# A change to a kernel

A Trainium2 kernel in raw Bass. Each change is traced through the code before it is run; then its result is given, and at the end why.

## The inputs

From the reference program:

~~~python
kernel_name = 'mk_early_fusion_d1_tok_img768_r4_8b5317'
~~~

The reference program's inputs, by name, type and shape:

~~~text
x: float32 [32, 3, 224, 224]
txt: float32 [32, 128, 192]
L0_tok_pl_w: float32 [192, 3, 16, 16]
L0_tok_pl_b: float32 [192]
L0_tok_pl_dw: float32 [192, 1, 3, 3]
L0_tok_pl_pw: float32 [192, 192, 1, 1]
L0_tok_pl_pwb: float32 [192]
L0_tok_pg_w1: float32 [192, 768, 1, 1]
L0_tok_pg_b1: float32 [192]
L0_tok_pg_dw: float32 [192, 1, 3, 3]
L0_tok_pg_pw: float32 [192, 192, 1, 1]
L0_tok_pg_pwb: float32 [192]
L0_tok_pg_w2: float32 [192, 192, 1, 1]
L0_tok_pg_b2: float32 [192]
L0_tok_alpha: float32 [1, 192, 1, 1]
L0_tok_f1_dw: float32 [192, 1, 3, 3]
L0_tok_f1_pw: float32 [192, 192, 1, 1]
L0_tok_f1_pwb: float32 [192]
L0_tok_f2_dw: float32 [192, 1, 3, 3]
L0_tok_f2_pw: float32 [192, 192, 1, 1]
L0_tok_f2_pwb: float32 [192]
L0_tok_f3_dw: float32 [192, 1, 3, 3]
L0_tok_f3_pw: float32 [192, 192, 1, 1]
L0_tok_f3_pwb: float32 [192]
L0_tok_ln_g: float32 [192]
L0_tok_ln_b: float32 [192]
L0_tok_cls: float32 [1, 1, 192]
L0_attn_qw1: float32 [192, 192]
L0_attn_qb1: float32 [192]
L0_attn_qw2: float32 [192, 192]
L0_attn_qb2: float32 [192]
L0_attn_kw1: float32 [192, 192]
L0_attn_kb1: float32 [192]
L0_attn_kw2: float32 [192, 192]
L0_attn_kb2: float32 [192]
L0_attn_vw1: float32 [192, 192]
L0_attn_vb1: float32 [192]
L0_attn_vw2: float32 [192, 192]
L0_attn_vb2: float32 [192]
L0_attn_ln_w: float32 [192]
L0_attn_ln_b: float32 [192]
L0_ffn_w_in: float32 [1024, 192]
L0_ffn_g_in: float32 [192]
L0_ffn_w_out: float32 [192, 512]
L0_ffn_g_out: float32 [512]
~~~

## The kernel

This version passes the check below. Parts that the changes do not touch are left out, as marked.

~~~python
import concourse.bass as bass
from concourse import mybir
from contextlib import ExitStack
F32 = mybir.dt.float32
BF16 = mybir.dt.bfloat16
F16 = mybir.dt.float16
ALU = mybir.AluOpType
ACT = mybir.ActivationFunctionType
AXX = mybir.AxisListType.X
P = 128
D = 192
DB = D - P
IMAGES, SIDE, PATCH, CHANNELS = 32, 14, 16, 3
PAIRS = IMAGES // 2
N_PATCH = SIDE * SIDE
N_TXT = 128
T = 1 + N_PATCH + N_TXT
TILES = 3
ROWS = [P, P, T - 2 * P]
# ... lines 20 to 22 left out
SPAN = 64
# ... lines 24 to 30 left out
PW_ = SIDE + 2
PAD_A = (2 * SIDE + 3) * PW_
PAD_B = PW_ * PW_
# ... lines 34 to 51 left out
PW_G, PW_W2, PW_L = range(3)
# ... lines 53 to 64 stand in the diff
    with ctx:
        def sb(name, shape, dt=F32):
            return ctx.enter_context(nc.sbuf_tensor(name, shape, dt))
        def sem(name):
            return ctx.enter_context(nc.semaphore(name))
# ... lines 70 to 89 left out
        c_ws = sb("c_ws", [P, 10])
        x_sb = sb("x_sb", [P, KC, 2 * N_PATCH])
        padA = [sb(f"padA{i}", [P, PAD_A]) for i in range(3)]
        padB = [sb(f"padB{i}", [P, PAD_B]) for i in range(3)]
# ... lines 94 to 101 left out
        mv_tok = sb("mv_tok", [P, 4, 2])
        rs_tok, nm_tok = sb("rs_tok", [P, 4]), sb("nm_tok", [P, 4])
        h_sb = sb("h_sb", [P, NT, D])
# ... lines 105 to 110 left out
        v_sb = sb("v_sb", [P, TILES, 2, D])
        sc0 = sb("sc0", [P, 2, 2 * P])
        sc1 = sb("sc1", [P, 2, P + ROWS[2]])
        sc2 = sb("sc2", [P, 2, ROWS[2]])
        y_sb = sb("y_sb", [P, NT, D])
        st_a = sb("st_a", [P, NT, 6])
        mv_a = sb("mv_a", [P, NT, 2])
        rs_a, nm_a = sb("rs_a", [P, NT]), sb("nm_a", [P, NT])
        st_y = sb("st_y", [P, NT, 6])
        mv_y = sb("mv_y", [P, NT, 2])
        rs_y, nm_y = sb("rs_y", [P, NT]), sb("nm_y", [P, NT])
        h2 = [sb(f"h2_{i}", [P, NT, D]) for i in range(2)]
# ... lines 123 to 128 stand in the diff
        th = sb("th", [P, HID])
# ... lines 130 to 135 left out
        s2 = sb("s2", [P, 8])
        dq2 = [sb(f"dq2_{i}", [P, 1]) for i in range(2)]
        o_sb = [sb(f"o_sb{i}", [P, D]) for i in range(2)]
# ... lines 139 to 143 left out
        pF = pGT[:, 2 * P:2 * P + D]
        s_early = sem("s_early")
        s_cst = sem("s_cst")
        s_zero = sem("s_zero")
        s_gate = sem("s_gate")
        s_abs = sem("s_abs")
        s_abs2 = sem("s_abs2")
        s_wq = sem("s_wq")
        s_fold = sem("s_fold")
        s_foldev = sem("s_foldev")
        x_loaded = sem("x_loaded")
        emb_full, emb_out = sem("emb_full"), sem("emb_out")
        e_tap, h_tap = sem("e_tap"), sem("h_tap")
        e_mul, h_mul = sem("e_mul"), sem("h_mul")
        e_sum, h_sum = sem("e_sum"), sem("h_sum")
        e_pw, h_pw = sem("e_pw"), sem("h_pw")
        g_act, glob_saved, loc_saved, f1_act = sem("g_act"), sem("glob_saved"), sem("loc_saved"), sem("f1_act")
        h_mixed, r_added = sem("h_mixed"), sem("r_added")
        z_step = sem("z_step")
        z_aff = sem("z_aff")
        tok_h, cls_put, txt_loaded = sem("tok_h"), sem("cls_put"), sem("txt_loaded")
        ln1 = sem("ln1")
        hb_done = sem("hb_done")
        stats_seen = sem("stats_seen")
        x_normed, y_normed, z_normed = sem("x_normed"), sem("y_normed"), sem("z_normed")
        at_full = sem("at_full")
        at_act = sem("at_act")
        v_ready, sc_masked = sem("v_ready"), sem("sc_masked")
        a6 = sem("a6")
        y_scaled, h2_ready = sem("y_scaled"), sem("h2_ready")
        f1s = sem("f1s")
        f_tr1, f_xq, f_in, f_th, f_y = sem("f_tr1"), sem("f_xq"), sem("f_in"), sem("f_th"), sem("f_y")
        f_ss, f_yg, f_s2, f_tr2, f_yq = sem("f_ss"), sem("f_yg"), sem("f_s2"), sem("f_tr2"), sem("f_yq")
        f_o, f_out = sem("f_o"), sem("f_out")
        rs_z, rs_1, rs_o, rs_f, rr_f, rr_h = (sem(x) for x in ("rs_z", "rs_1", "rs_o", "rs_f", "rr_f", "rr_h"))
# ... lines 179 to 184 stand in the diff
        def colB(name, lo=0, hi=P):
            i = 2 * VECTORS.index(name) + 1
            return c_col[lo:hi, i:i + 1]
# ... lines 188 to 192 left out
        def inner_A(t, img):
            lo = (1 + img * (SIDE + 1)) * PW_
            return t[:, lo:lo + SIDE * PW_].rearrange("p (r c) -> p r c", c=PW_)[:, :, 1:1 + SIDE]
        def inner_B(t, lo=0, hi=P):
# ... lines 197 to 199 left out
        def tap_view(t, rows, k):
            lo = (k // 3) * PW_
# ... lines 202 to 205 left out
            return ap.unsqueeze(1).to_broadcast([ap.shape[0], n, D])
# ... lines 207 to 212 stand in the diff
            if layer < F1_:
# ... lines 214 to 228 left out
                  (w_f3[:], f3w), (w_v2[:], v2w), (c_gout[:], gout), (c_mask[:], mask), (c_id[:], ident)]
# ... lines 230 to 236 stand in the diff
        N_ZERO = len(FILL)
        def all_turns(turn):
            for it in range(PAIRS + DEPTH - 1):
                turn(it, it % 2, [0 <= it - k < PAIRS for k in range(DEPTH)])
        block = ctx.enter_context(nc.Block())
        @block.sync
        def _(sp):
            def load_x(pair):
                if not first(pair):
# ... lines 246 to 255 stand in the diff
                    sp.wait_ge(hb_done, b)
                for img in range(2):
                    sp.dma_start(h_sb[ROWS[2]:P, img * TILES + 1, :],
                                 txt[b * 2 + img, 0:P - ROWS[2], :]).then_inc(txt_loaded, 16)
                    sp.dma_start(h_sb[0:ROWS[2], img * TILES + 2, :],
                                 txt[b * 2 + img, P - ROWS[2]:N_TXT, :]).then_inc(txt_loaded, 16)
            def load_cls(b):
                sp.wait_ge(tok_h, (b + 1) * 2)
# ... lines 264 to 269 stand in the diff
                    if not first(it):
                        load_x(it)
                if on[5]:
                    store(it - 5, 1)
# ... lines 274 to 280 stand in the diff
            for dst, src in EARLY:
                sp.dma_start(dst, src).then_inc(s_early, 16)
            load_x(0)
            for dst, src in CONSTS:
                sp.dma_start(dst, src).then_inc(s_cst, 16)
# ... lines 286 to 292 stand in the diff
            def square(i, chunks, dstA, dstB, n, after):
# ... lines 294 to 366 left out
            def scores(a, img):
# ... lines 368 to 370 left out
                at = 0
# ... lines 372 to 378 left out
            def mixed_values(a, i):
# ... lines 380 to 385 left out
                for j, (img, t) in enumerate(parts):
# ... lines 387 to 389 left out
                    elif t == 1:
                        mm(dst, sc1[:, img, 0:P], v_sb[:, 1, img, :], start=True, stop=False)
                        done = mm(dst, sc0[:, img, P:2 * P], v_sb[:, 0, img, :], start=False, stop=True)
                    else:
                        mm(dst, sc2[0:n2, img, :], v_sb[0:n2, 2, img, :], start=True, stop=False)
# ... lines 395 to 438 stand in the diff
            def layer_ready(pair, layer):
# ... lines 440 to 469 left out
            def layer_F3(b, img):
# ... lines 471 to 474 left out
                for t, m in ((0, P), (1, ROWS[2])):
                    lo = t * P
# ... lines 477 to 480 left out
            def weight_totals():
                pe.wait_ge(s_zero, N_ZERO)
                pe.wait_ge(s_abs, 3)
                mm(pGT[:, 0:3], c_ones[:, :], c_ws[:, 0:3], start=True, stop=True).then_inc(s_abs2, 1)
            def turn(it, par, on):
                if on[6]:
                    rounded_hidden_transposes(it - 6, 4)
                if on[4]:
                    mlp_wide(it - 4, "qw2", U_Q2, hq)
                if on[6]:
                    ffn_out(it - 6, 4)
                if on[1]:
                    embed_chunk(it - 1, EMB_GA, range(2, 4))
                if on[5]:
                    rounded_token_transposes(it - 5, 0)
                if on[4]:
                    mlp_half(it - 4, "qw2", U_Q2, hq)
                if on[5]:
                    ffn_in(it - 5, 0)
                if on[4]:
                    mlp_wide(it - 4, "kw2", U_K2, hk)
                if on[3]:
# ... lines 503 to 515 stand in the diff
                    rounded_token_transposes(it - 5, 1)
# ... lines 517 to 591 left out
                if on[5]:
                    ffn_out(it - 5, 3)
# ... lines 594 to 604 stand in the diff
                    layer_L(it - 1)
# ... lines 606 to 620 left out
        def _(act):
# ... lines 622 to 659 left out
            def mixed_values_out(a, i):
# ... lines 661 to 667 left out
                lo, hi = (img * TILES + t for img, t in parts)
# ... lines 669 to 714 left out
            def round_tokens(f, par, n):
# ... lines 716 to 750 stand in the diff
                for n, (scratch, w) in enumerate(((hb_sb, w_in32[:, 0, :]), (w_g, w_in32[:, 1, :]),
                                                  (h2[0], w_out32[:].rearrange("p a b -> p (a b)")))):
                    go(scratch[:].rearrange("p a b -> p (a b)")[:, 0:w.shape[1]], w, ACT.Abs,
                       accum_out=c_ws[:, n:n + 1]).then_inc(s_abs, 1)
            def glob_out(it):
                base = it * 2 * PWS
                act.wait_ge(e_pw, base + 2 * PW_G + 1)
                go(g2A[:, :], pA[:, 0:2 * N_PATCH], ACT.Gelu, bias=colA("pg_pwb"))
                act.wait_ge(e_pw, base + 2 * PW_G + 2)
# ... lines 760 to 775 left out
            def f1_out(it):
                base = it * 2 * PWS
                act.wait_ge(h_pw, base + 2 * PW_F1 + 1)
# ... lines 779 to 782 left out
            def turn(it, par, on):
                odd = 1 - par
# ... lines 785 to 858 left out
                if on[5]:
                    mean_square(it - 5, 4, odd)
                if on[0]:
                    products(it, G_, range(5, 6))
# ... lines 863 to 869 stand in the diff
                    mlp_out(it - 3, U_V1, hv, "vb1", ACT.Gelu, 0)
                if on[2]:
# ... lines 872 to 878 stand in the diff
                if on[3]:
# ... lines 880 to 882 left out
                if on[5]:
                    round_hidden(it - 5, 4)
                if on[3]:
                    mlp_out(it - 3, U_V1, hv, "vb1", ACT.Gelu, 2)
# ... lines 887 to 893 stand in the diff
                if on[2]:
                    products(it - 2, F3_, range(6, 7))
# ... lines 896 to 908 left out
                if on[4]:
# ... lines 910 to 916 stand in the diff
                    mlp_out(it - 3, U_K2, k2, "kb2", ACT.Identity, 0)
# ... lines 918 to 927 left out
                    mlp_out(it - 3, U_K2, k2, "kb2", ACT.Identity, 1)
# ... lines 929 to 935 stand in the diff
                if on[3]:
                    mlp_out(it - 3, U_K2, k2, "kb2", ACT.Identity, 2)
# ... lines 938 to 944 stand in the diff
                if on[0]:
# ... lines 946 to 1000 left out
# ... lines 1001 to 1016 stand in the diff
                    v.tensor_scalar(mm_, mx, c2, Q_EPS, ALU.mult, ALU.max).then_inc(f_s2, 1)
# ... lines 1018 to 1024 stand in the diff
            def taps(pair, s, *ks):
                tap, base = taps_at(pair, s)
                pad, acc = padA[min(s, 2)], accA[ACC[s]][:, 1:1 + ROWS_A * SIDE]
                run = pAcc[:, 0:ROWS_A * SIDE]
                for k in ks:
                    if k == 0:
# ... lines 1031 to 1049 left out
                        v.tensor_scalar(grid(run), tap_view(pad, ROWS_A, k), tapcol(s, 0, k), None,
                                        ALU.mult).then_inc(tap, 1)
                    else:
                        dve.wait_ge(tap, base + k)
# ... lines 1054 to 1110 left out
            def input_stats(a):
# ... lines 1112 to 1119 left out
                v.tensor_scalar(rs_a[:, :], mv_a[:, :, 1], LN_EPS, None, ALU.add).then_inc(ln1, 1)
# ... lines 1121 to 1128 left out
            def output_stats(a):
# ... lines 1130 to 1136 left out
                v.tensor_scalar(nm_y[:, :], mv_y[:, :, 0], -1.0, None, ALU.mult)
                v.tensor_scalar(rs_y[:, :], mv_y[:, :, 1], LN_EPS, None, ALU.add).then_inc(a6, 1)
            def hidden_bn(f, par, tiles):
# ... lines 1140 to 1156 stand in the diff
                v.tensor_scalar(rs, mv_f[:, :, 1], LN_EPS, None, ALU.add).then_inc(f1s, 1)
            def token_gain(f, par, tiles):
# ... lines 1159 to 1176 stand in the diff
                dve.wait_ge(rs_f, f + 1)
                v.tensor_tensor(t1, mv_f[:, :, 1], rs, ALU.mult).then_inc(f1s, 1)
                dve.wait_ge(f1s, base + 6)
                v.tensor_tensor(ms, t1, rs, ALU.mult).then_inc(f1s, 1)
                dve.wait_ge(f1s, base + 7)
                v.tensor_scalar(rr, ms, RMS_EPS, None, ALU.add).then_inc(f1s, 1)
            def token_scale_3(f, par):
                rs, t1, ms, rr, c1, mx, mm_, inv, qs, hd, kk, ks = (sm[par][:, j, :] for j in range(12))
                count = [f * F1_STEPS + 8]
                def done(ins):
                    count[0] = count[0] + 1
                    ins.then_inc(f1s, 1)
                    dve.wait_ge(f1s, count[0])
# ... lines 1190 to 1192 left out
                done(v.tensor_scalar(mm_, t1, Q_EPS, None, ALU.max))
                done(v.reciprocal(inv, mm_))
                done(v.tensor_scalar(hd, mm_, c_ws[:, 8:9], None, ALU.mult))
                done(v.scalar_tensor_tensor(kk, hd, 2.0, hd, ALU.mult, ALU.mult))
# ... lines 1197 to 1219 stand in the diff
                m = ROWS[t]
                src = pT[(U_V2 + t) % 2][0:m, 0:2 * D].rearrange("p (i d) -> p i d", i=2)
                v.tensor_tensor(v_sb[0:m, t, :, :], src, wide(row("vb2", m), 2), ALU.add).then_inc(v_ready, 1)
            def scores_out(a, img):
# ... lines 1224 to 1228 left out
                v.tensor_tensor(sc2[0:n2, img, :], src[0:n2, SEAM + n1:SEAM + n1 + n2], c_mask[0:n2, 0:n2],
                                ALU.mult).then_inc(sc_masked, 1)
# ... lines 1231 to 1250 left out
            def turn(it, par, on):
                odd = 1 - par
# ... lines 1253 to 1255 left out
                if on[2]:
                    taps(it - 2, F2_, 0)
                    taps(it - 2, F2_, 1)
                if on[5]:
                    finished(it - 5, 1, odd)
                if on[2]:
                    taps(it - 2, F2_, 2)
                if on[5]:
                    hidden_round(0, it - 5, 2, odd)
                    hidden_round(1, it - 5, 2, odd)
# ... lines 1266 to 1284 left out
                if on[5]:
                    lifted(it - 5, 3)
                if on[1]:
                    taps(it - 1, L_, 0)
                    taps(it - 1, L_, 1)
                    taps(it - 1, L_, 2)
                    taps(it - 1, L_, 3)
# ... lines 1292 to 1303 stand in the diff
# ... lines 1304 to 1320 left out
                if on[4]:
                    token_gain(it - 4, par, range(0, 3))
                if on[2]:
                    add_loc(it - 2)
                    taps(it - 2, F3_, 0)
# ... lines 1326 to 1332 stand in the diff
                    if first(it - 1):
# ... lines 1334 to 1342 left out
                if on[2]:
# ... lines 1344 to 1355 stand in the diff
                    token_scale_3(it - 4, par)
                if on[2]:
                    taps(it - 2, F3_, 4)
                    taps(it - 2, F3_, 5)
                if on[5]:
                    finished(it - 5, 4, odd)
# ... lines 1362 to 1381 stand in the diff
                if on[4]:
                    gated(it - 4, 0)
# ... lines 1384 to 1393 left out
                if on[2]:
# ... lines 1395 to 1401 stand in the diff
                    hidden_round(0, it - 4, 0, par)
# ... lines 1403 to 1429 left out
                if on[0]:
                    taps(it, G_, 1)
                if on[4]:
                    hidden_round(0, it - 4, 1, par)
                    finished(it - 4, 0, par)
                if on[0]:
                    taps(it, G_, 2)
                if on[2]:
                    input_bn(it - 2, range(0, 3))
                if on[4]:
                    hidden_round(1, it - 4, 1, par)
# ... lines 1441 to 1487 left out
        def _(pool):
            g = nc.gpsimd
            def root(ap):
# ... lines 1491 to 1504 stand in the diff
                pr = prod[ACC[s] ^ 1]
                if j == 0:
                    pool.wait_ge(muls, made + 1)
                    g.tensor_tensor(pr[:, 0:2, :], pr[:, 0:2, :], pr[:, 2:4, :], ALU.add).then_inc(added, 1)
                elif j == 1:
                    pool.wait_ge(muls, made + 2)
                    g.tensor_tensor(pr[:, 4:6, :], pr[:, 4:6, :], pr[:, 6:8, :], ALU.add).then_inc(added, 1)
                elif j == 2:
                    pool.wait_ge(added, base + 2)
                    g.tensor_tensor(pr[:, 0:2, :], pr[:, 0:2, :], pr[:, 4:6, :], ALU.add).then_inc(added, 1)
                elif j == 3:
                    pool.wait_ge(added, base + 3)
                    g.tensor_tensor(pr[:, 0, :], pr[:, 0, :], pr[:, 1, :], ALU.add).then_inc(added, 1)
                else:
# ... lines 1519 to 1524 left out
                    pool.wait_ge(added, base + 4)
                    g.tensor_tensor(accB[ACC[s]][:, 1:1 + N_PATCH], pr[:, 0, :], pr[:, TAPS - 1, :],
                                    ALU.add).then_inc(added, 1)
            def center(rs, nm, at, after):
                root(rs[:, :]).then_inc(after, 1)
                pool.wait_ge(after, at)
                g.tensor_tensor(nm[:, :], nm[:, :], rs[:, :], ALU.mult).then_inc(after, 1)
# ... lines 1532 to 1537 left out
            def output_gain(f):
                pool.wait_ge(y_normed, (f + 1) * 2)
                g.tensor_tensor(y_sb[:, :, :], y_sb[:, :, :], wide(row("attn_ln_w"), NT),
                                ALU.mult).then_inc(y_scaled, 1)
# ... lines 1542 to 1548 stand in the diff
                pool.wait_ge(tok_h, (c + 1) * 2)
                pool.wait_ge(cls_put, (c + 1) * 32)
                pool.wait_ge(txt_loaded, (c + 1) * 64)
                if not first(c):
                    pool.wait_ge(h2_ready, c)
                g.tensor_tensor(hb_sb[:, :, :], h_sb[:, :, :], wide(row("attn_ln_b"), NT),
                                ALU.add).then_inc(hb_done, 1)
# ... lines 1556 to 1558 left out
            def first_root(f, par):
                pool.wait_ge(f1s, f * F1_STEPS + 3)
                root(sm[par][:, 0, :]).then_inc(rs_f, 1)
            def second_root(f, par):
                pool.wait_ge(f1s, f * F1_STEPS + 8)
                root(sm[par][:, 3, :]).then_inc(rr_f, 1)
            def token_gain(b, t):
                if first(b):
                    pool.wait_ge(s_cst, ALL_CONSTS)
                pool.wait_ge(z_normed, b + 1)
                m = (P, ROWS[2])[t]
                g.tensor_tensor(z_tok[0:m, t, :, :], z_tok[0:m, t, :, :], wide(row("ln_g", m), 2),
                                ALU.mult).then_inc(z_aff, 1)
# ... lines 1572 to 1579 left out
            def turn(it, par, on):
# ... lines 1581 to 1616 left out
                if on[5]:
                    hidden_scale(it - 5, 4)
                    hidden_root(it - 5, 4)
                if on[4]:
                    second_root(it - 4, par)
# ... lines 1622 to 1629 stand in the diff
                    sum_products(it - 2, F3_, 3)
# ... lines 1631 to 1739 left out
~~~

## The check

Each version is built for the chip and then run in the instruction-level simulator with its race detector on. The run must end, and the outputs must be finite and agree with the reference within bounds. A version can fail by a data race, a semaphore race, a deadlock, NaN or inf, wrong values, a read of memory that it has not written, or a refusal by the build. The simulator fills memory that was never written with NaN and refuses most reads of bytes that still belong to an earlier tile.

## Change 1, to the kernel above

~~~diff
--- before.py
+++ after.py
@@ -53,12 +53,28 @@
 PW_F1, PW_F2, PW_F3 = range(3)
 PWS = 3
 NT = 2 * TILES
+NF = NT - 1
+SPARE = ROWS[2] - SPAN
+LEFT = (11, PAIRS - 1)
 F1_STEPS, S2_STEPS, WQ_STEPS, GATE_STEPS = 16, 6, 14, 8
 DEPTH = 7
 def first(pair):
     return pair == 0
 def last(pair):
     return pair == PAIRS - 1
+def tiles_of(f):
+    return NF + (f in LEFT)
+def tile_no(f, n):
+    return f * NF + sum(x < f for x in LEFT) + n
+def left_rows(f):
+    return 2 * SPARE * (f - (LEFT[0] if f > LEFT[0] else -1))
+def rows_of(f, n):
+    return P if n < NF else left_rows(f)
+def stores_of(f, n):
+    return 1 if n not in (2, NF) else 2 if n == 2 else left_rows(f) // SPARE
+TILE_LIST = [(f, n) for f in range(PAIRS) for n in range(tiles_of(f))]
+def stores_before(g, parity):
+    return 16 * sum(stores_of(*TILE_LIST[i]) for i in range(parity, g, 2))
 def build(nc, xt, txt, cls, squares, f3w, v2w, plw, w1w, haar, cols, broads, gout, win, wout, mask,
           ident, out):
     ctx = ExitStack()
@@ -123,6 +139,7 @@
         st_f = sb("st_f", [P, NT, 6])
         mv_f = sb("mv_f", [P, NT, 2])
         sm = [sb(f"sm{i}", [P, 12, NT]) for i in range(2)]
+        left = [sb(f"left{i}", [P, D]) for i in range(2)]
         w_g = sb("w_g", [P, NT, D])
         r1 = sb("r1", [P, NT, 2 * P])
         xq = sb("xq", [P, 2, P], BF16)
@@ -179,6 +196,7 @@
         f_e = sem("f_e")
         r1_ready, r2_ready = sem("r1_ready"), sem("r2_ready")
         stored = [sem("stored0"), sem("stored1")]
+        taken, joined = sem("taken"), sem("joined")
         def colA(name):
             i = 2 * VECTORS.index(name)
             return c_col[:, i:i + 1]
@@ -207,6 +225,8 @@
         def low16(ap):
             h = ap.bitcast(F16)
             return h[:, 0:h.shape[1]:2]
+        def joint(f, par, n):
+            return h2[par][:, n, :] if n < NF else left[f > LEFT[0]][0:left_rows(f), :]
         def tok_cols(t):
             return slice(t * P, t * P + ROWS[t])
         def taps_at(pair, layer):
@@ -230,7 +250,7 @@
         ALL_EARLY, ALL_CONSTS = 16 * len(EARLY), 16 * len(CONSTS)
         Y_UNITS = ((U_Y, ((0, 0), (0, 1))), (U_Y + 1, ((0, 2), (1, 2))), (U_Y + 2, ((1, 0), (1, 1))))
         CELLS = [(img, t, (P, ROWS[2])[t]) for img in range(2) for t in range(2)]
-        FILL = [(t[:], 0.0) for t in (*padA, *padB, h_sb, y_sb, v_sb, sc2, mv_tok, mv_a, mv_y, mv_f, w_g)]
+        FILL = [(t[:], 0.0) for t in (*padA, *padB, *sm, h_sb, y_sb, v_sb, sc2, mv_tok, mv_a, mv_y, mv_f, w_g)]
         FILL += [(t[:, 0:1], 0.0) for t in (*accA, *accB)]
         FILL += [(c_mhalf[:], -0.5)]
         FILL += [(q2[:, 2:4, :], 0.0), (sc0[:, :, SEAM:2 * P], 0.0), (r1[:, :, D:2 * P], MAGIC_H), (c_ones[:], 1.0)]
@@ -246,10 +266,28 @@
                     sp.wait_ge(emb_full, pair * EMBS)
                 sp.dma_start(x_sb[:].rearrange("p k n -> p (k n)"), xt[pair]).then_inc(x_loaded, 16)
             def store(f, n):
-                img, t = n // TILES, n % TILES
-                sp.wait_ge(f_out, f * NT + n + 1)
-                sp.dma_start(out[f * 2 + img, tok_cols(t), :],
-                             o_sb[n % 2][0:ROWS[t], :]).then_inc(stored[n % 2], 16)
+                at = tile_no(f, n) % 2
+                sp.wait_ge(f_out, tile_no(f, n) + 1)
+                if n == NF:
+                    for i in range(left_rows(f) // SPARE):
+                        image = 2 * f + 2 - left_rows(f) // SPARE + i
+                        sp.dma_start(out[image, T - SPARE:T, :],
+                                     o_sb[at][i * SPARE:(i + 1) * SPARE, :]).then_inc(stored[at], 16)
+                elif n == 2:
+                    for img in range(2):
+                        sp.dma_start(out[f * 2 + img, 2 * P:T - SPARE, :],
+                                     o_sb[at][img * SPAN:(img + 1) * SPAN, :]).then_inc(stored[at], 16)
+                else:
+                    img, t = n // TILES, n % TILES
+                    sp.dma_start(out[f * 2 + img, tok_cols(t), :], o_sb[at][:, :]).then_inc(stored[at], 16)
+            def join(f, par):
+                sp.wait_ge(h2_ready, f + 1)
+                lo = left_rows(f) - 2 * SPARE
+                for img in range(2):
+                    sp.dma_start(left[f > LEFT[0]][lo + img * SPARE:lo + (img + 1) * SPARE, :],
+                                 h2[par][SPAN:ROWS[2], 2 + img * TILES, :]).then_inc(taken, 16)
+                sp.wait_ge(taken, (f + 1) * 32)
+                sp.dma_start(h2[par][SPAN:P, 2, :], h2[par][0:SPAN, 2 + TILES, :]).then_inc(joined, 16)
             def load_txt(b):
                 if not first(b):
                     sp.wait_ge(x_normed, b * TILES)
@@ -264,6 +302,8 @@
                 for img in range(2):
                     sp.dma_start(h_sb[0:1, img * TILES, :], cls).then_inc(cls_put, 16)
             def turn(it, par, on):
+                if on[4]:
+                    join(it - 4, par)
                 if on[5]:
                     store(it - 5, 0)
                 if on[0]:
@@ -274,7 +314,8 @@
                     store(it - 5, 2)
                     store(it - 5, 3)
                     store(it - 5, 4)
-                    store(it - 5, 5)
+                    if it - 5 in LEFT:
+                        store(it - 5, 5)
                 if on[2]:
                     load_txt(it - 2)
                     load_cls(it - 2)
@@ -286,7 +327,7 @@
             sp.wait_ge(s_zero, N_ZERO)
             all_turns(turn)
             for parity in range(2):
-                sp.wait_ge(stored[parity], 16 * PAIRS * TILES)
+                sp.wait_ge(stored[parity], stores_before(len(TILE_LIST), parity))
         @block.tensor
         def _(pe):
             mm = nc.tensor.matmul
@@ -395,44 +436,44 @@
                         done = mm(dst, sc1[:, img, P:P + n2], v_sb[:, 1, img, :], start=False, stop=True)
                 done.then_inc(at_full, 1)
             def rounded_token_transposes(f, n):
-                m = ROWS[n % TILES]
+                m = rows_of(f, n)
                 if n == 0 and first(f):
                     pe.wait_ge(s_wq, WQ_STEPS)
-                pe.wait_ge(r1_ready, f * NT + n + 1)
+                pe.wait_ge(r1_ready, tile_no(f, n) + 1)
                 if not (first(f) and n == 0):
-                    pe.wait_ge(f_y, (f * NT + n) * 2)
+                    pe.wait_ge(f_y, tile_no(f, n) * 2)
                 if not (first(f) and n < 2):
-                    pe.wait_ge(f_out, f * NT + n - 1)
+                    pe.wait_ge(f_out, tile_no(f, n) - 1)
                 for c in range(2):
                     done = nc.tensor.transpose(pGT16[:, c * P:c * P + m], low16(r1[0:m, n, c * P:(c + 1) * P]),
                                                c_id16[0:m, 0:m])
                 done.then_inc(f_tr1, 1)
             def ffn_in(f, n):
-                m = ROWS[n % TILES]
-                pe.wait_ge(f_xq, f * NT + n + 1)
+                m = rows_of(f, n)
+                pe.wait_ge(f_xq, tile_no(f, n) + 1)
                 if not (first(f) and n < 2):
-                    pe.wait_ge(f_yq, f * NT + n - 1)
+                    pe.wait_ge(f_yq, tile_no(f, n) - 1)
                 for half, dst in ((0, pUP), (1, pGT)):
                     for c in range(2):
                         done = mm(dst[0:m, :], xq[:, c, 0:m], w_in[:, c, half * HID:(half + 1) * HID],
                                   start=c == 0, stop=c == 1)
                 done.then_inc(f_in, 1)
             def rounded_hidden_transposes(f, n):
-                m = ROWS[n % TILES]
-                pe.wait_ge(r2_ready, f * NT + n + 1)
-                if last(f) and n == NT - 1:
-                    pe.wait_ge(f_yq, f * NT + n)
+                m = rows_of(f, n)
+                pe.wait_ge(r2_ready, tile_no(f, n) + 1)
+                if last(f) and n == NF:
+                    pe.wait_ge(f_yq, tile_no(f, n))
                 else:
-                    pe.wait_ge(f_y, (f * NT + n + 2) * 2)
+                    pe.wait_ge(f_y, (tile_no(f, n) + 2) * 2)
                 for c in range(4):
                     done = nc.tensor.transpose(pUP16[:, c * P:c * P + m], low16(r2[0:m, c * P:(c + 1) * P]),
                                                c_id16[0:m, 0:m])
                 done.then_inc(f_tr2, 1)
             def ffn_out(f, n):
-                m = ROWS[n % TILES]
-                pe.wait_ge(f_yq, f * NT + n + 1)
+                m = rows_of(f, n)
+                pe.wait_ge(f_yq, tile_no(f, n) + 1)
                 if not (first(f) and n == 0):
-                    pe.wait_ge(f_out, f * NT + n)
+                    pe.wait_ge(f_out, tile_no(f, n))
                 for c in range(4):
                     done = mm(pF[0:m, :], yq[:, c, 0:m], w_out[:, c, :], start=c == 0, stop=c == 3)
                 done.then_inc(f_o, 1)
@@ -503,13 +544,15 @@
                     layer_F3(it - 3, 0)
                     layer_F3(it - 3, 1)
                 if on[6]:
-                    rounded_hidden_transposes(it - 6, 5)
+                    if it - 6 in LEFT:
+                        rounded_hidden_transposes(it - 6, 5)
                 if on[1]:
                     embed_chunk(it - 1, EMB_GA, range(4, 6))
                 if on[4]:
                     mlp_half(it - 4, "kw2", U_K2, hk)
                 if on[6]:
-                    ffn_out(it - 6, 5)
+                    if it - 6 in LEFT:
+                        ffn_out(it - 6, 5)
                 if on[4]:
                     values(it - 4, 0)
                 if on[5]:
@@ -594,11 +637,13 @@
                 if on[3]:
                     mlp_wide(it - 3, "vw1", U_V1, xT)
                 if on[5]:
-                    rounded_token_transposes(it - 5, 5)
+                    if it - 5 in LEFT:
+                        rounded_token_transposes(it - 5, 5)
                 if on[0]:
                     embed_chunk(it, EMB_GA, range(0, 2))
                 if on[5]:
-                    ffn_in(it - 5, 5)
+                    if it - 5 in LEFT:
+                        ffn_in(it - 5, 5)
                 if on[3]:
                     mlp_half(it - 3, "vw1", U_V1, xT)
                 if on[1]:
@@ -716,35 +761,35 @@
                 if n == 0:
                     act.wait_ge(f1s, (f + 1) * F1_STEPS)
                     if not first(f):
-                        act.wait_ge(f_tr1, f * NT)
-                m = ROWS[n % TILES]
+                        act.wait_ge(f_tr1, tile_no(f, 0))
+                m = rows_of(f, n)
                 go(r1[0:m, n, 0:D], w_g[0:m, n, :], ACT.Copy, scale=sm[par][0:m, 8, n:n + 1],
                    bias=MAGIC_H).then_inc(r1_ready, 1)
             def round_hidden(f, n):
-                m = ROWS[n % TILES]
-                act.wait_ge(f_s2, (f * NT + n + 1) * S2_STEPS)
+                m = rows_of(f, n)
+                act.wait_ge(f_s2, (tile_no(f, n) + 1) * S2_STEPS)
                 go(r2[0:m, :], yg[0:m, :], ACT.Copy, scale=s2[0:m, 6:7], bias=MAGIC_H).then_inc(r2_ready, 1)
             def rounded_hidden(f, n):
-                m = ROWS[n % TILES]
-                act.wait_ge(f_tr2, f * NT + n + 1)
+                m = rows_of(f, n)
+                act.wait_ge(f_tr2, tile_no(f, n) + 1)
                 if not (first(f) and n == 0):
-                    act.wait_ge(f_o, f * NT + n)
+                    act.wait_ge(f_o, tile_no(f, n))
                 src = pUP16[:, 0:4 * P].rearrange("p (c n) -> p c n", c=4)
                 go(yq[:, :, 0:m], src[:, :, 0:m], ACT.Copy, bias=-HALF_BIAS).then_inc(f_yq, 1)
             def rounded_tokens(f, n):
-                m = ROWS[n % TILES]
-                act.wait_ge(f_tr1, f * NT + n + 1)
+                m = rows_of(f, n)
+                act.wait_ge(f_tr1, tile_no(f, n) + 1)
                 src = pGT16[:, 0:2 * P].rearrange("p (c n) -> p c n", c=2)
                 go(xq[:, :, 0:m], src[:, :, 0:m], ACT.Copy, bias=-HALF_BIAS).then_inc(f_xq, 1)
             def gate_tanh(f, n, par):
-                m = ROWS[n % TILES]
-                act.wait_ge(f_in, f * NT + n + 1)
+                m = rows_of(f, n)
+                act.wait_ge(f_in, tile_no(f, n) + 1)
                 go(th[0:m, :], pGT[0:m, :], ACT.Tanh, scale=sm[par][0:m, 9, n:n + 1]).then_inc(f_th, 1)
             def mean_square(f, n, par):
-                m = ROWS[n % TILES]
-                act.wait_ge(f_y, (f * NT + n + 1) * 2)
+                m = rows_of(f, n)
+                act.wait_ge(f_y, (tile_no(f, n) + 1) * 2)
                 go(sq_f[0:m, :], y_f[0:m, :], ACT.Square, accum_out=s2[0:m, 0:1]).then_inc(f_ss, 1)
-                act.wait_ge(f_ss, f * NT + n + 1)
+                act.wait_ge(f_ss, tile_no(f, n) + 1)
                 go(s2[0:m, 1:2], s2[0:m, 0:1], ACT.Copy, scale=sm[par][0:m, 11, n:n + 1], bias=RMS_EPS).then_inc(f_e, 1)
             def weight_sums():
                 act.wait_ge(s_cst, ALL_CONSTS)
@@ -863,7 +908,8 @@
                 if on[2]:
                     products(it - 2, F3_, range(0, 1))
                 if on[5]:
-                    rounded_tokens(it - 5, 5)
+                    if it - 5 in LEFT:
+                        rounded_tokens(it - 5, 5)
                 if on[2]:
                     products(it - 2, F3_, range(1, 2))
                 if on[3]:
@@ -872,7 +918,8 @@
                     products(it - 2, F3_, range(2, 3))
                     products(it - 2, F3_, range(3, 4))
                 if on[5]:
-                    gate_tanh(it - 5, 5, odd)
+                    if it - 5 in LEFT:
+                        gate_tanh(it - 5, 5, odd)
                 if on[2]:
                     products(it - 2, F3_, range(4, 5))
                     products(it - 2, F3_, range(5, 6))
@@ -887,7 +934,8 @@
                 if on[0]:
                     products(it, G_, range(7, 8))
                 if on[5]:
-                    mean_square(it - 5, 5, odd)
+                    if it - 5 in LEFT:
+                        mean_square(it - 5, 5, odd)
                     rounded_hidden(it - 5, 4)
                 if on[4]:
                     round_tokens(it - 4, par, 0)
@@ -910,7 +958,8 @@
                     gate_tanh(it - 4, 0, par)
                     round_tokens(it - 4, par, 1)
                 if on[5]:
-                    round_hidden(it - 5, 5)
+                    if it - 5 in LEFT:
+                        round_hidden(it - 5, 5)
                 if on[0]:
                     products(it, G_, range(8, 9))
                 if on[3]:
@@ -929,7 +978,8 @@
                 if on[1]:
                     products(it - 1, F1_, range(4, 5))
                 if on[5]:
-                    rounded_hidden(it - 5, 5)
+                    if it - 5 in LEFT:
+                        rounded_hidden(it - 5, 5)
                 if on[4]:
                     mean_square(it - 4, 0, par)
                     round_tokens(it - 4, par, 4)
@@ -938,7 +988,8 @@
                 if on[0]:
                     embed_out(it, EMB_GA)
                 if on[4]:
-                    round_tokens(it - 4, par, 5)
+                    if it - 4 in LEFT:
+                        round_tokens(it - 4, par, 5)
                     rounded_tokens(it - 4, 1)
                 if on[2]:
                     token_norm(it - 2)
@@ -1001,16 +1052,16 @@
         def _(dve):
             v = nc.vector
             def hidden_round(j, f, n, par):
-                m = ROWS[n % TILES]
-                base = (f * NT + n) * S2_STEPS
+                m = rows_of(f, n)
+                base = tile_no(f, n) * S2_STEPS
                 ss, e, c2, mx, mm_, inv, qs = (s2[0:m, j:j + 1] for j in range(7))
                 if j == 0:
-                    dve.wait_ge(f_yg, f * NT + n + 1)
+                    dve.wait_ge(f_yg, tile_no(f, n) + 1)
                     if not (first(f) and n == 0):
-                        dve.wait_ge(r2_ready, f * NT + n)
+                        dve.wait_ge(r2_ready, tile_no(f, n))
                     v.tensor_reduce(mx, yg[0:m, :], AXX, ALU.max, apply_absolute_value=True).then_inc(f_s2, 1)
                 elif j == 1:
-                    dve.wait_ge(rr_h, f * NT + n + 1)
+                    dve.wait_ge(rr_h, tile_no(f, n) + 1)
                     v.tensor_scalar(c2, e, sm[par][0:m, 10, n:n + 1], None, ALU.mult).then_inc(f_s2, 1)
                 elif j == 2:
                     dve.wait_ge(f_s2, base + 2)
@@ -1018,7 +1069,7 @@
                 elif j == 3:
                     dve.wait_ge(f_s2, base + 3)
                     v.reciprocal(inv, mm_).then_inc(f_s2, 1)
-                    v.tensor_scalar(dq2[n % 2][0:m, :], mm_, c_ws[0:m, 9:10], None, ALU.mult).then_inc(f_s2, 1)
+                    v.tensor_scalar(dq2[tile_no(f, n) % 2][0:m, :], mm_, c_ws[0:m, 9:10], None, ALU.mult).then_inc(f_s2, 1)
                 else:
                     dve.wait_ge(f_s2, base + 4)
                     v.tensor_scalar(qs, inv, 127.0, c2, ALU.mult, ALU.mult).then_inc(f_s2, 1)
@@ -1140,17 +1191,20 @@
                 if tiles[0] == 0:
                     dve.wait_ge(h2_ready, f + 1)
                 for n in tiles:
-                    m = ROWS[n % TILES]
-                    done = v.bn_stats(st_f[0:m, n, :], h2[par][0:m, n, :])
-                if tiles[-1] == NT - 1:
+                    if n == 2:
+                        dve.wait_ge(joined, (f + 1) * 16)
+                    done = v.bn_stats(st_f[:, n, :], h2[par][:, n, :])
+                if tiles[-1] == 2:
+                    if f in LEFT:
+                        done = v.bn_stats(st_f[0:left_rows(f), NF, :], joint(f, par, NF))
                     done.then_inc(f1s, 1)
             def token_scale_0(f, par):
                 base = f * F1_STEPS
                 rs = sm[par][:, 0, :]
                 dve.wait_ge(f1s, base + 1)
                 dve.sem_inc(stats_seen, 1)
-                for n in range(NT):
-                    m = ROWS[n % TILES]
+                for n in range(tiles_of(f)):
+                    m = rows_of(f, n)
                     done = v.bn_aggr(mv_f[0:m, n, :], st_f[0:m, n, :])
                 done.then_inc(f1s, 1)
                 dve.wait_ge(f1s, base + 2)
@@ -1159,18 +1213,20 @@
                 if tiles[0] == 0:
                     dve.wait_ge(f1s, f * F1_STEPS + 3)
                     if not first(f):
-                        dve.wait_ge(r1_ready, f * NT)
+                        dve.wait_ge(r1_ready, tile_no(f, 0))
+                if tiles[-1] == NF - 1 and f in LEFT:
+                    tiles = range(tiles[0], NT)
                 for n in tiles:
-                    m = ROWS[n % TILES]
-                    done = v.scalar_tensor_tensor(w_g[0:m, n, :], h2[par][0:m, n, :], mv_f[0:m, n, 0:1],
+                    m = rows_of(f, n)
+                    done = v.scalar_tensor_tensor(w_g[0:m, n, :], joint(f, par, n), mv_f[0:m, n, 0:1],
                                                   row("g_in", m), ALU.subtract, ALU.mult)
-                if tiles[-1] == NT - 1:
+                if tiles[-1] >= NF - 1:
                     done.then_inc(f1s, 1)
             def token_scale_1(f, par):
                 base = f * F1_STEPS
                 mx = sm[par][:, 5, :]
                 dve.wait_ge(f1s, base + 4)
-                v.tensor_reduce(mx, w_g[:, :, :], AXX, ALU.max, apply_absolute_value=True).then_inc(f1s, 1)
+                v.tensor_reduce(mx[:, 0:tiles_of(f)], w_g[:, 0:tiles_of(f), :], AXX, ALU.max, apply_absolute_value=True).then_inc(f1s, 1)
             def token_scale_2(f, par):
                 base = f * F1_STEPS
                 rs, t1, ms, rr = (sm[par][:, j, :] for j in range(4))
@@ -1197,23 +1253,24 @@
                 done(v.scalar_tensor_tensor(ks, kk, 1.0 / HID, kk, ALU.mult, ALU.mult))
                 v.scalar_tensor_tensor(qs, inv, 127.0, c1, ALU.mult, ALU.mult).then_inc(f1s, 1)
             def gated(f, n):
-                m = ROWS[n % TILES]
-                dve.wait_ge(f_th, f * NT + n + 1)
+                m = rows_of(f, n)
+                dve.wait_ge(f_th, tile_no(f, n) + 1)
                 v.scalar_tensor_tensor(ya[0:m, :], th[0:m, :], 1.0, pGT[0:m, :], ALU.add,
                                        ALU.mult).then_inc(f_y, 1)
             def finished(f, n, par):
-                m = ROWS[n % TILES]
-                dve.wait_ge(f_o, f * NT + n + 1)
+                m = rows_of(f, n)
+                dve.wait_ge(f_o, tile_no(f, n) + 1)
+                at = tile_no(f, n) % 2
                 if not (first(f) and n < 2):
-                    dve.wait_ge(stored[n % 2], (f * TILES + n // 2) * 16)
-                v.scalar_tensor_tensor(o_sb[n % 2][0:m, :], pF[0:m, :], dq2[n % 2][0:m, :],
-                                       h2[par][0:m, n, :], ALU.mult, ALU.add).then_inc(f_out, 1)
+                    dve.wait_ge(stored[at], stores_before(tile_no(f, n), at))
+                v.scalar_tensor_tensor(o_sb[at][0:m, :], pF[0:m, :], dq2[tile_no(f, n) % 2][0:m, :],
+                                       joint(f, par, n), ALU.mult, ALU.add).then_inc(f_out, 1)
             def lifted(f, n):
-                m = ROWS[n % TILES]
-                dve.wait_ge(f_y, (f * NT + n) * 2 + 1)
+                m = rows_of(f, n)
+                dve.wait_ge(f_y, tile_no(f, n) * 2 + 1)
                 if not (first(f) and n == 0):
-                    dve.wait_ge(f_yg, f * NT + n)
-                    dve.wait_ge(f_ss, f * NT + n)
+                    dve.wait_ge(f_yg, tile_no(f, n))
+                    dve.wait_ge(f_ss, tile_no(f, n))
                 v.tensor_tensor(y_f[0:m, :], ya[0:m, :], pUP[0:m, :], ALU.mult).then_inc(f_y, 1)
             def values_out(a, t):
                 dve.wait_ge(at_full, a * UNITS + U_V2 + t + 1)
@@ -1292,12 +1349,12 @@
                 if on[5]:
                     finished(it - 5, 2, odd)
                 if on[4]:
-                    hidden_bn(it - 4, par, range(0, 3))
+                    hidden_bn(it - 4, par, (0, 1, 3))
                 if on[1]:
                     taps(it - 1, L_, 4)
                     taps(it - 1, L_, 5)
                 if on[4]:
-                    hidden_bn(it - 4, par, range(3, 6))
+                    hidden_bn(it - 4, par, (4, 2))
                 if on[5]:
                     hidden_round(0, it - 5, 3, odd)
                     hidden_round(1, it - 5, 3, odd)
@@ -1326,7 +1383,7 @@
                 if on[5]:
                     finished(it - 5, 3, odd)
                 if on[4]:
-                    token_gain(it - 4, par, range(3, 6))
+                    token_gain(it - 4, par, range(3, NF))
                 if on[5]:
                     hidden_round(0, it - 5, 4, odd)
                 if on[1]:
@@ -1344,12 +1401,14 @@
                     taps(it - 2, F3_, 1)
                 if on[5]:
                     hidden_round(3, it - 5, 4, odd)
-                    gated(it - 5, 5)
+                    if it - 5 in LEFT:
+                        gated(it - 5, 5)
                 if on[2]:
                     taps(it - 2, F3_, 2)
                 if on[5]:
                     hidden_round(4, it - 5, 4, odd)
-                    lifted(it - 5, 5)
+                    if it - 5 in LEFT:
+                        lifted(it - 5, 5)
                 if on[2]:
                     taps(it - 2, F3_, 3)
                 if on[4]:
@@ -1362,20 +1421,25 @@
                 if on[2]:
                     taps(it - 2, F3_, 6)
                 if on[5]:
-                    hidden_round(0, it - 5, 5, odd)
-                    hidden_round(1, it - 5, 5, odd)
+                    if it - 5 in LEFT:
+                        hidden_round(0, it - 5, 5, odd)
+                    if it - 5 in LEFT:
+                        hidden_round(1, it - 5, 5, odd)
                 if on[2]:
                     taps(it - 2, F3_, 7)
                 if on[5]:
-                    hidden_round(2, it - 5, 5, odd)
+                    if it - 5 in LEFT:
+                        hidden_round(2, it - 5, 5, odd)
                 if on[2]:
                     taps(it - 2, F3_, 8)
                 if on[5]:
-                    hidden_round(3, it - 5, 5, odd)
+                    if it - 5 in LEFT:
+                        hidden_round(3, it - 5, 5, odd)
                 if on[1]:
                     mix(it - 1)
                 if on[5]:
-                    hidden_round(4, it - 5, 5, odd)
+                    if it - 5 in LEFT:
+                        hidden_round(4, it - 5, 5, odd)
                 if on[1]:
                     taps(it - 1, F1_, 0)
                     taps(it - 1, F1_, 1)
@@ -1395,7 +1459,8 @@
                     token_biased(it - 2, 1)
                     token_stats(it - 2)
                 if on[5]:
-                    finished(it - 5, 5, odd)
+                    if it - 5 in LEFT:
+                        finished(it - 5, 5, odd)
                 if on[1]:
                     taps(it - 1, F1_, 5)
                 if on[4]:
@@ -1491,14 +1556,14 @@
                 m, n = ap.shape
                 return g.tensor_tensor(ap, ap, c_mhalf[0:m, 0:n], ALU.pow)
             def hidden_scale(f, n):
-                m = ROWS[n % TILES]
-                pool.wait_ge(f_y, (f * NT + n + 1) * 2)
+                m = rows_of(f, n)
+                pool.wait_ge(f_y, (tile_no(f, n) + 1) * 2)
                 if not (first(f) and n == 0):
-                    pool.wait_ge(r2_ready, f * NT + n)
+                    pool.wait_ge(r2_ready, tile_no(f, n))
                 g.tensor_tensor(yg[0:m, :], y_f[0:m, :], c_gout[0:m, :], ALU.mult).then_inc(f_yg, 1)
             def hidden_root(f, n):
-                pool.wait_ge(f_e, f * NT + n + 1)
-                root(s2[0:ROWS[n % TILES], 1:2]).then_inc(rr_h, 1)
+                pool.wait_ge(f_e, tile_no(f, n) + 1)
+                root(s2[0:rows_of(f, n), 1:2]).then_inc(rr_h, 1)
             def sum_products(pair, s, j):
                 muls, made = muls_at(pair, s)
                 added, base = sums_at(pair, s)
@@ -1542,7 +1607,8 @@
             def output_add(f, par):
                 pool.wait_ge(y_scaled, f + 1)
                 if not first(f) and not first(f - 1):
-                    pool.wait_ge(f_out, (f - 1) * NT)
+                    pool.wait_ge(f_out, tile_no(f - 1, 0))
+                    pool.wait_ge(joined, (f - 1) * 16)
                 g.tensor_tensor(h2[par][:, :, :], y_sb[:, :, :], hb_sb[:, :, :],
                                 ALU.add).then_inc(h2_ready, 1)
             def biased_tokens(c):
@@ -1622,8 +1688,10 @@
                 if on[2]:
                     sum_products(it - 2, F3_, 0)
                 if on[5]:
-                    hidden_root(it - 5, 5)
-                    hidden_scale(it - 5, 5)
+                    if it - 5 in LEFT:
+                        hidden_root(it - 5, 5)
+                    if it - 5 in LEFT:
+                        hidden_scale(it - 5, 5)
                 if on[2]:
                     sum_products(it - 2, F3_, 1)
                     sum_products(it - 2, F3_, 2)
~~~

### Trace

1. The hunks in order.
- Constants and helpers: `NF`, `SPARE`, `LEFT`, `tiles_of`, `tile_no`, `left_rows`, `rows_of`, `stores_of`, `stores_before`.
- SBUF: `left`, two [P, 192] fp32 tiles. Semaphores: `taken`, `joined`. Helper: `joint`.
- `FILL`: adds both `sm` tiles.
- SP: new `store`, new `join`, and a new final `stored` wait.
- PE: `rounded_token_transposes`, `ffn_in`, `rounded_hidden_transposes` and `ffn_out` re-indexed by `tile_no`; tile 5 calls guarded by `LEFT`. Banks behind `pGT`, `pUP`, `pF`.
- ACT: the round, tanh and mean-square helpers re-indexed, tile 5 guarded.
- DVE: `hidden_round`, `hidden_bn`, `token_scale_0/1`, `token_gain`, `gated`, `finished`, `lifted` re-indexed, with new tile orders.
- Pool: `hidden_scale` and `hidden_root` re-indexed; `output_add` waits on `joined`.

2. Constants. T = 1 + 196 + 128 = 325, so `ROWS[2]` = 69, `SPARE` = 5 and `NF` = 5. `LEFT` = (11, 15). `left_rows` gives 10 at f = 0, 120 at 11, 10 at 12 and 40 at 15, all within 128 partitions. `tile_no(0,4)` = 4, `tile_no(1,0)` = 5, `tile_no(11,5)` = 60, `tile_no(12,0)` = 61, `tile_no(15,5)` = 81. The numbering is dense, with 82 tiles in all.

3. `join`. For f = 0, rows 64:69 of tiles 2 and 5 go to `left[0]` rows 0:5 and 5:10. SP waits `taken` >= 32, then copies tile 5 rows 0:64 over tile 2 rows 64:128. Could the overwrite pass the read of rows 64:69? The Trainium skill on DMA says only the full completion count orders dependent DMAs; `sp.wait_ge(taken, (f + 1) * 32)` is that count, and no later `taken` increment is in flight at that point. Closed.

4. Readers of the joined tile. `hidden_bn` gets (0, 1, 3), then (4, 2); n == 2 waits `joined` >= (f + 1) * 16. The reads of `left` follow in the same DVE list, and `joined` is issued after `taken`. Could join f+1 contribute to the wait for join f? Join f+1 needs `h2_ready` f+2, which needs the attention values of pair f+1. PE's `values(it - 4, 0)` puts those in turn f+5, and `v_ready` comes from DVE `values_out`. Its call site is left out, but it cannot act before that matmul work, while DVE's `hidden_bn` for f sits in turn f+4. No failure is shown.

5. The h2 reuse. `output_add(f)` waits `f_out` >= `tile_no(f - 1, 0)` and `joined` >= (f - 1) * 16. For f = 2 these are 5 and 16, which is all of pair 0. For f = 13 the first is 61, including the extra tile of pair 11. Closed by those two lines.

6. Counts of f1s. `hidden_bn` increments once, where `tiles[-1] == 2`. `token_gain` over range(0, 3) ends at 2 and does not increment; range(3, 5) ends at 4, or at 5 for a LEFT pair, and increments once. The step total stays as it was.

7. Unwritten columns. `token_scale_1` writes `mx` only over `tiles_of(f)` columns, so column 5 is stale or filled. The new `FILL` entry writes `sm`, and `mv_f` was already filled. The engine waits on `s_zero` outside the printed PE and SP ones are in lines left out. No unwritten read is shown.

8. Stores. `finished(1, 0)` has tile number 5, parity 1, so it waits `stored[1]` >= 16 * (tiles 1 and 3) = 32, both of which are stored by single DMAs. `finished(0, 4)` waits `stored[0]` >= 16 + 32 = 48, matching tile 0 once and tile 2 twice. The final counts come from the same list. Closed.

9. PE hidden transposes. The new lines are:
`if last(f) and n == NF: pe.wait_ge(f_yq, tile_no(f, n))`
`else: pe.wait_ge(f_y, (tile_no(f, n) + 2) * 2)`.
`f_y` gains one in `gated` and one in `lifted`, two per tile. The wait is therefore for the tile with number `tile_no(f, n) + 1` to be lifted. Which tile is that for n = 4?
- Before the change it was tile 5 of the same pair, whose `ffn_in(it - 5, 5)` lay in PE's preceding turn.
- After the change, for a pair outside LEFT, it is tile 0 of pair f+1.

10. Does PE reach that tile's `ffn_in` before the wait? The PE turn begins:
`if on[6]: rounded_hidden_transposes(it - 6, 4)`
then `mlp_wide`, `ffn_out(it - 6, 4)`, an embed chunk, `rounded_token_transposes(it - 5, 0)`, `mlp_half`, and `ffn_in(it - 5, 0)`. In turn 6, it - 6 = 0 and it - 5 = 1. The wait is `f_y` >= (4 + 2) * 2 = 12. Pair 0 has five tiles, giving 10. The missing two must come from `gated(1, 0)` and `lifted(1, 0)`.

11. Their inputs. `gated(1, 0)` waits `f_th` >= `tile_no(1,0)` + 1 = 6. ACT's `gate_tanh(1, 0)` waits `f_in` >= 6. `f_in` is incremented only at the end of `ffn_in`, and the sixth increment is `ffn_in(1, 0)`, behind the blocked wait in PE's own stream. `lifted(1, 0)` waits `f_y` >= 11, which needs `gated(1, 0)`.

12. Could something else release it? The start of the PE turn up to `ffn_in(it - 5, 0)` is printed without a gap and unaltered by the diff. A second call for tile (1, 0) in a left-out line of turn 5 would give `f_tr1` and `f_in` an extra count per pair, against the one-per-tile waits such as `act.wait_ge(f_in, tile_no(f, n) + 1)`. TensorE may pull a weight load ahead, but the Trainium skill on TensorE keeps matmuls in program order, and a wait ahead of them holds their stream. No printed DVE line raises `f_y` for a skipped tile: `gated(it - 5, 5)` and `lifted(it - 5, 5)` run only for a LEFT pair. The cycle stands: PE wait on `f_y` 12, DVE on `f_th` 6, ACT on `f_in` 6, PE.

13. Remaining places. For f = 11, n = 4 the next tile is (11, 5), computed in the earlier turn, and n = 5 is transposed after `ffn_in(12, 0)`; those waits can be met. For f = 15, n = 5 the `f_yq` branch applies. Only the thirteen-plus ordinary pairs lack the order, the first being pair 0. `left` adds 1,536 bytes per partition, a small growth.

14. Weighing. The joins, stores and counts hold as far as printed. The wait of step 9 cannot be met for pair 0 on any schedule: every engine list reaches it at PE turn 6, before any LEFT pair. The forecast is a hang, with PE waiting for `f_y` 12 while only 10 can arrive.

Verdict before the run: it deadlocks (chance of passing: 3 in 100).

### Result

The version deadlocked.

~~~text
DeadlockException: Deadlock detected!
simulate(): machine quiescent with 36 timeline(s) still parked — deadlock:
  core 0 I-10099: parked on SemWait { wait: SyncWait { sync_type: semaphore, id: 155, ant_name: Some("f_o"), wait_mode: sem_ge_imm, wait_value: Some(5), wait_reg: None }, receive_overhead_ns: 11 }
  core 0 I-123: parked on SemWait { wait: SyncWait { sync_type: semaphore, id: 156, ant_name: Some("f_out"), wait_mode: sem_ge_imm, wait_value: Some(5), wait_reg: None }, receive_overhead_ns: 0 }
  core 0 I-1299: parked on SemWait { wait: SyncWait { sync_type: semaphore, id: 149, ant_name: Some("f_y"), wait_mode: sem_ge_imm, wait_value: Some(12), wait_reg: None }, receive_overhead_ns: 29 }
  core 0 I-15023: parked on SemWait { wait: SyncWait { sync_type: semaphore, id: 115, ant_name: Some("h_mul"), wait_mode: sem_ge_imm, wait_value: Some(24), wait_reg: None }, receive_overhead_ns: 35 }
[cut]
~~~

## Trying a fix

Steps 9 to 12 found this fault: PE's `f_y` wait for 12 is `rounded_hidden_transposes(0, 4)`. DVE, however, likely stands at `finished(0, 4)`, waiting `f_o` 5, before `gated(1, 0)`; SP's `f_out` 5 is `store(0, 4)`. The message is cut. The same slip: `rounded_token_transposes(f, 0)` follows `ffn_out(f - 1, 4)` without waiting for its `pF` reader.

~~~diff
--- before.py
+++ after.py
@@ -443,5 +443,7 @@
                 if not (first(f) and n == 0):
                     pe.wait_ge(f_y, tile_no(f, n) * 2)
-                if not (first(f) and n < 2):
+                if n == 0 and not first(f) and f - 1 not in LEFT:
+                    pe.wait_ge(f_out, tile_no(f, n))
+                elif not (first(f) and n < 2):
                     pe.wait_ge(f_out, tile_no(f, n) - 1)
                 for c in range(2):
@@ -462,5 +464,5 @@
                 m = rows_of(f, n)
                 pe.wait_ge(r2_ready, tile_no(f, n) + 1)
-                if last(f) and n == NF:
+                if (last(f) and n == NF) or (n == NF - 1 and f not in LEFT):
                     pe.wait_ge(f_yq, tile_no(f, n))
                 else:
~~~

For ordinary pairs tile 4 now waits for `f_yq` of tile 3; `r2_ready` already implies its own lift. `ffn_out(f, 4)` waits for the `pUP` evacuation before `ffn_in(f + 1, 0)`. The added `f_out` wait protects `pF`, and DVE reached `finished(0, 4)` with PE still at turn 6's start, so it should not block. The remaining risk is a hidden race or count around `joined`, `left` or the filled `sm` tiles. Chance of passing: 80 in 100.

The patched version passed the check.

The pass confirms the patch with all 14 ordinary pairs drained through their own last tile; the patched version was not run on a chip. It cures the fault. The `f_out` hunk was not tested alone, so the `pF` slip is read from the code and no run shows it. Its wait belongs before the transposes: if `pGT16`, whose definition is left out, views `pGT`, they write the bank that holds `pF`, and the Trainium skill on PSUM makes a TensorE write beside a Vector read of one bank and quadrant an error on the chip, even at disjoint columns. The cause states the `pF` slip too widely: after pair 11, `tile_no(f, n) - 1` at (12, 0) is 60, which counts `finished(11, 4)`. The message names no engine and no line, so DVE's and SP's positions are read from the printed lists and the counts.

## Why change 1 failed

A wait holds its queue, so its producer must not stand behind it; the rule comes from the code and the message. Before the change the tile after (0, 4) was (0, 5), whose `ffn_in` stood in PE's preceding turn. That order also protected `pF`: at (f + 1, 0) the `f_out` wait asked for one tile less than all of pair f, which was tile 4. With five tiles the same formula reaches only tile 3, though `ffn_out(f, 4)` has just written `pF`. A chip would hang too (not run), since semaphore waits hold the queue there as well.

The trace in hindsight. Steps 9 to 11 decided it: 12 wanted, 10 available, and `ffn_in(1, 0)` behind the wait.

Step 12's "DVE on `f_th` 6, ACT on `f_in` 6" is false as a parked state. By printed order DVE stops earlier, at `finished(0, 4)` on `f_o` 5, and ACT at `rounded_hidden(0, 4)` on `f_tr2` 5. Both need PE to pass its wait, so the patched version cures them by letting PE go first.

Step 14's "every engine list reaches it at PE turn 6" is false: the wait stands in PE's list alone, and DVE and ACT stop in their turn 5. The trace also did not follow the `pF` reader across the boundary of an ordinary pair.

Steps 4 and 7 lean on left-out lines; the pass supports them in the simulator.

To carry over. When a change drops a tile from a software-pipelined kernel, recheck each wait that looks one tile ahead or counts back from the next tile. The next tile may now belong to the next pair, so confirm on every engine's queue that its producers stand before the waits that need it, and that the last reader of each shared buffer is still counted.
